# A change to a kernel

A Trainium2 kernel in raw Bass. Each change is traced through the code before it is run; then its result is given, and at the end why.

## The inputs

From the reference program:

~~~python
kernel_name = 'mk_dlrm_tower_d1_rec_r8_15f584'
~~~

The reference program's inputs, by name, type and shape:

~~~text
dense_ctx: float32 [512, 16]
ids: int32 [512, 32]
tbl_0: float32 [1000, 256]
tbl_1: float32 [12500, 256]
tbl_2: float32 [1250, 256]
tbl_3: float32 [1250, 256]
tbl_4: float32 [1250, 256]
tbl_5: float32 [1000, 256]
tbl_6: float32 [12500, 256]
tbl_7: float32 [12500, 256]
tbl_8: float32 [1000, 256]
tbl_9: float32 [1000, 256]
tbl_10: float32 [1250, 256]
tbl_11: float32 [1250, 256]
tbl_12: float32 [12500, 256]
tbl_13: float32 [1000, 256]
tbl_14: float32 [1250, 256]
tbl_15: float32 [12500, 256]
tbl_16: float32 [12500, 256]
tbl_17: float32 [1000, 256]
tbl_18: float32 [1250, 256]
tbl_19: float32 [1000, 256]
tbl_20: float32 [12500, 256]
tbl_21: float32 [12500, 256]
tbl_22: float32 [1000, 256]
tbl_23: float32 [1250, 256]
tbl_24: float32 [1250, 256]
tbl_25: float32 [1000, 256]
tbl_26: float32 [1250, 256]
tbl_27: float32 [1000, 256]
tbl_28: float32 [1000, 256]
tbl_29: float32 [1000, 256]
tbl_30: float32 [1000, 256]
tbl_31: float32 [1250, 256]
W_top1: float32 [512, 512]
b_top1: float32 [512]
W_top2: float32 [512, 256]
b_top2: float32 [256]
W_top3: float32 [256, 1]
~~~

## The kernel

This version passes the check below.

~~~python
from contextlib import ExitStack
import numpy as np
import concourse.bass as bass
from concourse import mybir
F32 = mybir.dt.float32
F32R = mybir.dt.float32r
I32 = mybir.dt.int32
ALU = mybir.AluOpType
ACT = mybir.ActivationFunctionType
P = 128
Q = 32
QUADS = P // Q
N_FIELDS = 32
LOOKED_UP = 6
GATHERED = N_FIELDS - LOOKED_UP
PER_GATHER = 4
SAMPLES = P // PER_GATHER
GROUP = QUADS
GROUPS = SAMPLES // GROUP
OWN_GATHERS = GATHERED // PER_GATHER
SHARED = GATHERED % PER_GATHER
SHARERS = P // (SAMPLES * SHARED)
GATHERS = OWN_GATHERS + 1, OWN_GATHERS
FILLS = [2] * (OWN_GATHERS // 2) + [1], [2] * (OWN_GATHERS // 2)
LAST_FILLS = [1] * OWN_GATHERS
LAST_SAMPLES = SAMPLES // 2
LAST_FIELDS = P // LAST_SAMPLES
BLOCK = 128
BATCHES = BLOCK // SAMPLES
AT_ONCE = 2
FIRST = 8
SIDE = FIRST - 1
JJ = (N_FIELDS - FIRST) // QUADS
OWN_ROWS = FIRST + JJ
SIDE_PLACES = (OWN_ROWS, 0, JJ - 1), (OWN_ROWS + FIRST, JJ - 1, SIDE)
KEEP = 8
ROWS = 14
TABLES = 2
TABLE_IDS = 4
ONE_HOTS = 8
AHEAD = 4
WARM_UP = 9
FIRST_IDS = 4
LAST_QUADS = range(2), range(2, QUADS)
COPIED_BY_ACT = 0, 3
TURNED_BY_ACT = 0, 1, 3
FILLS_BEHIND = {6: (0, 1, 2), 9: (3, 4, 5), 11: (6, 7, 8), 14: (9, 10, 11), 17: (12, 13, 14), 20: (15, 16, 17),
                23: (18, 19)}
EARLY = 20
PAUSED_FOR_LOOKUPS, PAUSED_FOR_PRODUCTS = 15, 18
FIRST_WEIGHTS = 14
KEPT_IN = {0: (2, 3), 1: (4, 5), 2: (6, 7), 3: (8,), 4: (9,), 5: (10,), 6: (11,), 7: (12,), 8: (13,), 9: (14,),
           10: (15,)}
FILLS_IN = [1, 2, 1, 2, 2, 3, 2, 3, 3, 2, 3, 2, 3, 4, 6]
ROUNDS = len(FILLS_IN)
LAYER1_IN = {5: (0, [3, 4, 5, 6, 7]), 9: (1, [3, 4, 5, 6, 7]), 13: (2, [3, 4, 5, 6, 7])}
LAYER1_BEHIND = {4: (0, [0, 1, 2]), 8: (1, [0, 1, 2]), 12: (2, [0, 1, 2])}
RELU1_IN = {5: 0, 9: 1, 13: 2}
LAYER2_IN = {6: 0, 10: 1}
LAYER3_IN = {7: 0, 11: 1}
FOUND_BANKS = [(2, 3), (0, 1)] * 3
PRODUCTS_FREE = 5
def build_tower(nc, table, first_ids, ids, small_tables, small_ids, dense, w1, w2, b2, w3, out):
    D = table.shape[1]
    DC = D // P
    B = out.shape[1]
    NB = B // BLOCK
    NM = NB * BATCHES
    H1, H2 = w1.shape[2], w2.shape[2]
    N1, N2 = H1 // P, H2 // P
    KR, CHUNKS = small_tables.shape[1:3]
    TWOS = LOOKED_UP * CHUNKS // 2
    NG = sum(GATHERS) * NM // SHARERS
    NF = sum(len(fills) for fills in FILLS) * NM // SHARERS + len(LAST_FILLS) - len(FILLS[1])
    assert DC == 2 and KR == P and N_FIELDS == Q and SHARERS == 2 and KEEP % SHARERS == 0
    assert NF == EARLY + sum(FILLS_IN) and ROUNDS == NM - 1
    with ExitStack() as ctx:
        def sb(name, shape, dt=F32):
            return ctx.enter_context(nc.sbuf_tensor(name, shape, dt))
        def sem(name):
            return ctx.enter_context(nc.semaphore(name))
        first_sb = sb("first_sb", [P, CHUNKS + 2 * FIRST_IDS], I32)
        chunk_rows_sb = first_sb[:, 0:CHUNKS].bitcast(F32)
        first_gather_ids = first_sb[:, CHUNKS:].rearrange("p (h i) -> p h i", h=2)
        ids_sb = sb("ids_sb", [P, 2 * (NG - FIRST_IDS)], I32)
        gather_ids = ids_sb[:].rearrange("p (h i) -> p h i", h=2)
        row_ids = sb("row_ids", [P, NG], I32)
        ident = sb("ident", [P, P])
        small_ids_sb = sb("small_ids_sb", [KR, TABLE_IDS, B], I32)
        with nc.sbuf_tensor("low", [KR, TABLES, CHUNKS, D], F32R) as low:
            pass
        small_sb = sb("small_sb", [KR, TABLES, CHUNKS, D])
        high = sb("high", [KR, TABLES, CHUNKS, D], F32R)
        with nc.sbuf_tensor("flipped", [P, BATCHES, P], F32) as flipped, nc.sbuf_tensor("h2", [P, N2, BLOCK], F32) as h2:
            pass
        one_hot = sb("one_hot", [KR, ONE_HOTS, B], F32R)
        kept = sb("kept", [P, DC, B, LOOKED_UP])
        rows = sb("rows", [P, ROWS, D])
        xt = sb("xt", [P, KEEP, DC, SAMPLES, N_FIELDS])
        pairs = sb("pairs", [P, 2, SIDE + JJ, BLOCK])
        own_pairs = pairs[:, :, SIDE:, :]
        w1_sb = sb("w1_sb", [P, JJ, H1])
        w2_sb = sb("w2_sb", [P, N1, H2])
        w3_sb = sb("w3_sb", [P, N2])
        b2_sb = sb("b2_sb", [P, N2])
        h1 = sb("h1", [P, 2, N1, BLOCK])
        y = sb("y", [1, B])
        xt_ps = [ctx.enter_context(nc.psum_tensor(f"xt_ps{n}", [P, 512], F32)) for n in range(3)]
        banks = [ctx.enter_context(nc.psum_tensor(f"bank{n}", [P, 512], F32)) for n in range(5)]
        dots_ps = [bank[:, 0:GROUPS * AT_ONCE * Q].rearrange("p (g j) -> p g j", g=GROUPS) for bank in banks[2:4]]
        l1_ps = [[bank[:, n * BLOCK:(n + 1) * BLOCK] for n in range(N1)] for bank in (banks[4], banks[0])]
        l2_ps = [banks[1][:, n * BLOCK:(n + 1) * BLOCK] for n in range(N2)]
        l3_ps = banks[1][0:1, N2 * BLOCK:(N2 + 1) * BLOCK]
        flip_ps = [bank[:, 0:P] for bank in (banks[0], banks[4], banks[0], banks[3])]
        turn_ps = [bank[:, P:2 * P] for bank in (banks[0], banks[4], banks[0], banks[3])]
        last_l2_ps = [bank[:, 0:BLOCK] for bank in (xt_ps[2], xt_ps[0])]
        last_l3_ps = xt_ps[1][0:1, 0:BLOCK]
        first_ids_in = sem("first_ids_in")
        ids_in = sem("ids_in")
        first_chunk_in = sem("first_chunk_in")
        small_in = [[sem(f"small_in{k}_{c}") for c in range(0, CHUNKS, 2)] for k in range(TABLES)]
        small_ids_in = [sem(f"small_ids_in{k}") for k in range(TABLE_IDS)]
        no_pairs_zeroed = sem("no_pairs_zeroed")
        sides_moved_act = sem("sides_moved_act")
        sides_moved_dve = sem("sides_moved_dve")
        sides_in = [sem(f"sides_in{b}") for b in range(NB - 1)]
        last_sides_in = [sem(f"last_sides_in{m}") for m in range(BATCHES)]
        dense_in = [sem(f"dense_in{n}") for n in range(2)]
        w1_in = sem("w1_in")
        w2_in = sem("w2_in")
        biases_in = sem("biases_in")
        ident_zeroed = sem("ident_zeroed")
        ident_set = sem("ident_set")
        ids_ready = sem("ids_ready")
        high_ready = sem("high_ready")
        low_ready = sem("low_ready")
        one_hot_ready = sem("one_hot_ready")
        chunk_used = sem("chunk_used")
        found_kept = sem("found_kept")
        last_kept_dve = sem("last_kept_dve")
        gathered = [sem(f"gathered{n}") for n in range(ROWS)]
        transposed = sem("transposed")
        xt_act = sem("xt_act")
        xt_dve = sem("xt_dve")
        kept_act = sem("kept_act")
        kept_dve = sem("kept_dve")
        dots_half_done = sem("dots_half_done")
        dots_done = sem("dots_done")
        moved_act = sem("moved_act")
        moved_dve = sem("moved_dve")
        l1_done = sem("l1_done")
        h1_ready = sem("h1_ready")
        flip_done = sem("flip_done")
        flip_copied_act = sem("flip_copied_act")
        flip_copied_dve = sem("flip_copied_dve")
        turned = sem("turned")
        last_h1_act = sem("last_h1_act")
        last_h1_dve = sem("last_h1_dve")
        l2_done = sem("l2_done")
        h2_ready = sem("h2_ready")
        l3_done = sem("l3_done")
        y_ready = sem("y_ready")
        stored = sem("stored")
        def fills_of(n):
            return FILLS[n % SHARERS] if n < NM - 1 else LAST_FILLS
        def first_fill(n):
            return sum(len(fills_of(m)) for m in range(n))
        def batch_fill(f):
            n = next(m for m in range(NM) if f < first_fill(m + 1))
            return n, f - first_fill(n)
        def fill_gathers(f):
            n, u = batch_fill(f)
            first = sum(GATHERS[m % SHARERS] for m in range(n)) + sum(fills_of(n)[:u])
            return range(first, first + fills_of(n)[u])
        def by_dve(f):
            return f >= EARLY and f % 3 == 0 or f == NF - 1
        def moved_fills(f):
            on_dve = sum(by_dve(g) for g in range(f + 1))
            return f + 1 - on_dve, on_dve
        def shared(f):
            n, u = batch_fill(f)
            return n % SHARERS == 0 and u == len(FILLS[0]) - 1
        def shared_places(f):
            return xt_ps[f % 3][:, 0:DC * P].rearrange("d (b c r) -> d c b r", b=SHARERS, c=DC)
        def fill_parts(f):
            n, u = batch_fill(f)
            if shared(f):
                to = xt[:, n % KEEP:n % KEEP + SHARERS, :, :, GATHERED - SHARED:GATHERED]
                return (to.rearrange("d b c s f -> d (b c s) f"),
                        xt_ps[f % 3][:, 0:DC * P].rearrange("d (r f) -> d r f", f=SHARED))
            if n == NM - 1:
                h, t = divmod(u, OWN_GATHERS // 2)
                to = xt[:, n % KEEP, :, h * LAST_SAMPLES:(h + 1) * LAST_SAMPLES, t * LAST_FIELDS:(t + 1) * LAST_FIELDS]
                return to, xt_ps[f % 3][:, 0:DC * P].rearrange("d (c s f) -> d c s f", c=DC, f=LAST_FIELDS)
            at, fields = PER_GATHER * sum(fills_of(n)[:u]), PER_GATHER * fills_of(n)[u]
            to = xt[:, n % KEEP, :, :, at:at + fields]
            bank = xt_ps[f % 3][:, 0:DC * SAMPLES * fields]
            return (to.rearrange("d c s (t f) -> d (c s) t f", f=PER_GATHER),
                    bank.rearrange("d (t r f) -> d r t f", r=DC * SAMPLES, f=PER_GATHER))
        def kept_parts(n):
            return (xt[:, n % KEEP, :, :, GATHERED:], kept[:, :, n * SAMPLES:(n + 1) * SAMPLES, :])
        def highs(two):
            return two + 2
        def kept_before(k, d):
            uses = [DC * e + c for e in range(k) for c in range(DC) if FOUND_BANKS[e][c] == FOUND_BANKS[k][d]]
            return uses[-1] + 1 if uses else 0
        def kept_of(tables):
            return DC * tables
        def fills_in(r):
            return range(EARLY + sum(FILLS_IN[:r]), EARLY + sum(FILLS_IN[:r + 1]))
        def round_of(f):
            return next(r for r in range(ROUNDS) if f in fills_in(r))
        def source_of(n, s, n_rows, column, n_columns):
            at = s % AT_ONCE * Q + column
            return dots_ps[n % 2][Q * s:Q * s + n_rows, :, at:at + n_columns].rearrange("i g j -> i j g")
        def places(n, s):
            b, at = divmod(n * SAMPLES, BLOCK)
            return b % 2, slice(at + s * GROUPS, at + (s + 1) * GROUPS)
        def side_move(n, s):
            half, samples = places(n, s)
            return pairs[0:OWN_ROWS, half, :, samples], source_of(n, s, OWN_ROWS, 1, SIDE + JJ)
        def moves(n, s):
            half, samples = places(n, s)
            for q in range(1, QUADS):
                yield own_pairs[Q * q:Q * (q + 1), half, :, samples], source_of(n, s, Q, FIRST + q * JJ, JJ)
        def turned_parts(m):
            return (h1[:, (NB - 1) % 2, :, m * SAMPLES:(m + 1) * SAMPLES],
                    turn_ps[m].rearrange("p (k m) -> p k m", k=N1))
        def dve_quads(n):
            return range(3) if n < NM - 2 else LAST_QUADS[0]
        def act_quads(n):
            return range(len(dve_quads(n)), QUADS)
        block = ctx.enter_context(nc.Block())
        @block.sync
        def _(sp):
            sp.dma_start(first_sb[:], first_ids).then_inc(first_ids_in, 16)
            def load_dense(b):
                sp.dma_start(own_pairs[OWN_ROWS:OWN_ROWS + dense.shape[0], b % 2, 0, :],
                             dense[:, b * BLOCK:(b + 1) * BLOCK]).then_inc(dense_in[b % 2], 16)
            for k in range(LOOKED_UP):
                if k >= TABLE_IDS:
                    sp.wait_ge(one_hot_ready, (k - TABLE_IDS + 1) * CHUNKS)
                if k:
                    sp.dma_start(small_ids_sb[:, k % TABLE_IDS, :], small_ids[:, k, :].to_broadcast([KR, B])
                                 ).then_inc(small_ids_in[k % TABLE_IDS], 16)
                for c in range(0, CHUNKS, 2):
                    if k >= TABLES:
                        sp.wait_ge(chunk_used, (k - TABLES) * CHUNKS + c + 2)
                    first = c
                    if k == 0 and c == 0:
                        sp.dma_start(small_sb[:, 0, 0, :], small_tables[0][:, 0, :]).then_inc(first_chunk_in, 16)
                        first = 1
                    sp.dma_start(small_sb[:, k % TABLES, first:c + 2, :],
                                 small_tables[k][:, first:c + 2, :]).then_inc(small_in[k % TABLES][c // 2], 16)
                    if k == 0 and c == 0:
                        sp.dma_start(ids_sb[:], ids).then_inc(ids_in, 16)
                if k == 1:
                    for to, source in ((b2_sb, b2), (w3_sb, w3)):
                        sp.dma_start(to[:], source).then_inc(biases_in, 16)
                    sp.wait_ge(no_pairs_zeroed, 1)
                    load_dense(0)
                    load_dense(1)
            for j in range(JJ):
                sp.wait_ge(transposed, FIRST_WEIGHTS + j)
                sp.dma_start(w1_sb[:, j, :], w1[:, j, :]).then_inc(w1_in, 16)
            sp.dma_start(w2_sb[:], w2).then_inc(w2_in, 16)
            def place_sides(b, samples, into):
                for row, first, last in SIDE_PLACES:
                    sp.dma_start(own_pairs[row:row + FIRST, b % 2, 1:1 + last - first, samples],
                                 pairs[0:FIRST, b % 2, first:last, samples]).then_inc(into, 16)
            for b in range(NB):
                if b >= 2:
                    sp.wait_ge(l1_done, N1 * (b - 1))
                    load_dense(b)
                if b < NB - 1:
                    sp.wait_ge(sides_moved_act, BATCHES * (b + 1))
                    sp.wait_ge(sides_moved_dve, BATCHES * (b + 1))
                    place_sides(b, slice(0, BLOCK), sides_in[b])
            for m in range(BATCHES):
                sp.wait_ge(sides_moved_act, BATCHES * (NB - 1) + m + 1)
                sp.wait_ge(sides_moved_dve, BATCHES * (NB - 1) + m + 1)
                place_sides(NB - 1, slice(m * SAMPLES, (m + 1) * SAMPLES), last_sides_in[m])
            sp.wait_ge(y_ready, NB)
            sp.dma_start(out, y[:]).then_inc(stored, 16)
            sp.wait_ge(stored, 16)
        @block.gpsimd
        def _(pool):
            nc.gpsimd.memset(ident[:], 0.0).then_inc(ident_zeroed, 1)
            pool.wait_ge(ident_zeroed, 1)
            nc.gpsimd.affine_select(out=ident[:], in_=ident[:], compare_op=ALU.not_equal, fill=1.0, base=0,
                                    pattern=[[-1, P]], channel_multiplier=1).then_inc(ident_set, 1)
            pool.wait_ge(ids_ready, 1)
            for f in range(NF):
                if fill_gathers(f)[-1] >= ROWS:
                    e = next(e for e in range(f) if fill_gathers(f)[-1] - ROWS in fill_gathers(e))
                    pool.wait_ge(transposed, e + 1)
                    if e >= PAUSED_FOR_LOOKUPS:
                        pool.wait_ge(chunk_used, LOOKED_UP * CHUNKS)
                    if e >= PAUSED_FOR_PRODUCTS:
                        pool.wait_ge(dots_half_done, 1)
                    if e >= EARLY:
                        pool.wait_ge(dots_half_done, round_of(e) + 2)
                for i in fill_gathers(f):
                    if i == FIRST_IDS:
                        pool.wait_ge(ids_ready, 2)
                    nc.gpsimd.indirect_dma_start(
                        rows[:, i % ROWS, :], None, table, bass.IndirectOffsetOnAxis(ap=row_ids[:, i:i + 1], axis=0)
                    ).then_inc(gathered[i % ROWS], 16)
        @block.vector
        def _(dve):
            nc.vector.memset(own_pairs[0:Q], 0.0).then_inc(no_pairs_zeroed, 1)
            dve.wait_ge(first_ids_in, 16)
            nc.vector.tensor_tensor(row_ids[:, 0:FIRST_IDS], first_gather_ids[:, 0, :], first_gather_ids[:, 1, :],
                                    ALU.add).then_inc(ids_ready, 1)
            def prepare(two):
                for i in range(2 * two, 2 * two + 2):
                    k, c = divmod(i, CHUNKS)
                    if c == 0:
                        dve.wait_ge(small_ids_in[k % TABLE_IDS], 16 * (k // TABLE_IDS + 1))
                    if i >= ONE_HOTS:
                        dve.wait_ge(chunk_used, i - ONE_HOTS + 1)
                    nc.vector.tensor_scalar(one_hot[:, i % ONE_HOTS, :], small_ids_sb[:, k % TABLE_IDS, :],
                                            chunk_rows_sb[:, c:c + 1], None, ALU.is_equal).then_inc(one_hot_ready, 1)
                dve.wait_ge(high_ready, highs(two))
                k %= TABLES
                nc.vector.tensor_tensor(low[:, k, c - 1:c + 1, :], small_sb[:, k, c - 1:c + 1, :],
                                        high[:, k, c - 1:c + 1, :], ALU.subtract).then_inc(low_ready, 1)
            def take_xt(f):
                if by_dve(f):
                    dve.wait_ge(transposed, f + 1)
                    nc.vector.tensor_copy(*fill_parts(f)).then_inc(xt_dve, 1)
            def take_kept(n):
                if n % 2:
                    dve.wait_ge(found_kept, kept_of(LOOKED_UP) - 1)
                    dve.wait_ge(last_kept_dve, 1)
                    if n >= KEEP:
                        dve.wait_ge(dots_done, n - KEEP + 1)
                    nc.vector.tensor_copy(*kept_parts(n)).then_inc(kept_dve, 1)
            def move(n):
                dve.wait_ge(dots_done, n + 1)
                if n % BATCHES == 0 and n // BATCHES >= 2:
                    dve.wait_ge(l1_done, N1 * (n // BATCHES - 1))
                for s in dve_quads(n):
                    done = nc.vector.tensor_copy(*side_move(n, s))
                done.then_inc(sides_moved_dve, 1)
                for s in dve_quads(n):
                    for to, source in moves(n, s):
                        done = nc.vector.tensor_copy(to, source)
                done.then_inc(moved_dve, 1)
            def copy_flipped(m):
                dve.wait_ge(flip_done, m + 1)
                nc.vector.tensor_copy(flipped[:, m, :], flip_ps[m]).then_inc(flip_copied_dve, 1)
            for two in range(TWOS):
                prepare(two)
                if two == 0:
                    dve.wait_ge(ids_in, 16)
                    nc.vector.tensor_tensor(row_ids[:, FIRST_IDS:], gather_ids[:, 0, :], gather_ids[:, 1, :],
                                            ALU.add).then_inc(ids_ready, 1)
            dve.wait_ge(chunk_used, LOOKED_UP * CHUNKS)
            nc.vector.tensor_copy(kept[:, DC - 1, :, LOOKED_UP - 1], banks[FOUND_BANKS[LOOKED_UP - 1][DC - 1]][:]
                                  ).then_inc(last_kept_dve, 1)
            take_kept(1)
            for r in range(ROUNDS):
                if r:
                    move(r - 1)
                for n in KEPT_IN.get(r, ()):
                    take_kept(n)
                if r == ROUNDS - 1:
                    move(NM - 2)
                    dve.wait_ge(biases_in, 32)
                    dve.wait_ge(l2_done, (NB - 1) * N2)
                    for k in range(N2):
                        nc.vector.tensor_scalar(h2[:, k, :], l2_ps[k], b2_sb[:, k:k + 1], 0.0,
                                                ALU.add, ALU.max).then_inc(h2_ready, 1)
                for f in fills_in(r):
                    take_xt(f)
            move(NM - 1)
            copy_flipped(1)
            copy_flipped(2)
            dve.wait_ge(turned, 3)
            nc.vector.tensor_scalar(*turned_parts(2), 0.0, None, ALU.max).then_inc(last_h1_dve, 1)
            dve.wait_ge(l2_done, NB * N2)
            nc.vector.tensor_scalar(h2[:, N2 - 1, :], last_l2_ps[N2 - 1], b2_sb[:, N2 - 1:N2], 0.0,
                                    ALU.add, ALU.max).then_inc(h2_ready, 1)
        @block.scalar
        def _(act):
            act.dma_start(small_ids_sb[:, 0, :], small_ids[:, 0, :].to_broadcast([KR, B])).then_inc(small_ids_in[0], 16)
            def prepare(two):
                if two == 0:
                    act.wait_ge(first_chunk_in, 16)
                    nc.scalar.copy(high[:, 0, 0, :], small_sb[:, 0, 0, :]).then_inc(high_ready, 1)
                    act.wait_ge(small_in[0][0], 16)
                    nc.scalar.copy(high[:, 0, 1, :], small_sb[:, 0, 1, :]).then_inc(high_ready, 1)
                elif two < TWOS:
                    k, c = divmod(2 * two, CHUNKS)
                    act.wait_ge(small_in[k % TABLES][c // 2], 16 * (k // TABLES + 1))
                    k %= TABLES
                    nc.scalar.copy(high[:, k, c:c + 2, :], small_sb[:, k, c:c + 2, :]).then_inc(high_ready, 1)
            def keep_found(two):
                if 2 * (two + 1) % CHUNKS == 0:
                    k = 2 * two // CHUNKS
                    act.wait_ge(chunk_used, (k + 1) * CHUNKS)
                    for c in range(DC if k < LOOKED_UP - 1 else DC - 1):
                        nc.scalar.copy(kept[:, c, :, k], banks[FOUND_BANKS[k][c]][:]).then_inc(found_kept, 1)
            def take_xt(f):
                if not by_dve(f):
                    act.wait_ge(transposed, f + 1)
                    nc.scalar.copy(*fill_parts(f)).then_inc(xt_act, 1)
            def take_kept(n):
                if n % 2 == 0:
                    act.wait_ge(found_kept, kept_of(LOOKED_UP) - 1)
                    act.wait_ge(last_kept_dve, 1)
                    if n >= KEEP:
                        act.wait_ge(dots_done, n - KEEP + 1)
                    nc.scalar.copy(*kept_parts(n)).then_inc(kept_act, 1)
            def move(n):
                act.wait_ge(dots_done, n + 1)
                if n % BATCHES == 0 and n // BATCHES >= 2:
                    act.wait_ge(l1_done, N1 * (n // BATCHES - 1))
                for s in act_quads(n):
                    done = nc.scalar.copy(*side_move(n, s))
                done.then_inc(sides_moved_act, 1)
                for s in act_quads(n):
                    for to, source in moves(n, s):
                        done = nc.scalar.copy(to, source)
                done.then_inc(moved_act, 1)
            def relu1(b, of):
                act.wait_ge(l1_done, (b + 1) * N1)
                if b >= 2:
                    act.wait_ge(l2_done, (b - 1) * N2)
                nc.scalar.activation(h1[:, b % 2], of, ACT.Relu).then_inc(h1_ready, 1)
            def copy_flipped(m):
                act.wait_ge(flip_done, m + 1)
                nc.scalar.copy(flipped[:, m, :], flip_ps[m]).then_inc(flip_copied_act, 1)
            def relu_turned(m):
                act.wait_ge(turned, m + 1)
                nc.scalar.activation(*turned_parts(m), ACT.Relu).then_inc(last_h1_act, 1)
            def relu2(b, of, chunks):
                act.wait_ge(l2_done, b * N2 + chunks[-1] + 1)
                for k in chunks:
                    nc.scalar.activation(h2[:, k, :], of[k], ACT.Relu, bias=b2_sb[:, k:k + 1]).then_inc(h2_ready, 1)
            def keep_y(b, of):
                act.wait_ge(l3_done, b + 1)
                nc.scalar.copy(y[:, b * BLOCK:(b + 1) * BLOCK], of).then_inc(y_ready, 1)
            for two in range(AHEAD):
                prepare(two)
            for two in range(TWOS):
                prepare(two + AHEAD)
                keep_found(two)
                if two == TWOS - 1:
                    take_kept(0)
                for f in FILLS_BEHIND.get(two, ()):
                    take_xt(f)
            act.wait_ge(biases_in, 32)
            for r in range(ROUNDS):
                if r:
                    move(r - 1)
                for n in KEPT_IN.get(r, ()):
                    take_kept(n)
                if r in LAYER2_IN:
                    relu2(LAYER2_IN[r], l2_ps, range(N2))
                if r in LAYER3_IN:
                    keep_y(LAYER3_IN[r], l3_ps)
                if r in RELU1_IN:
                    b = RELU1_IN[r]
                    relu1(b, banks[4 if b % 2 == 0 else 0][:].rearrange("p (k m) -> p k m", k=N1))
                if r == ROUNDS - 1:
                    copy_flipped(0)
                    move(NM - 2)
                    relu_turned(0)
                for f in fills_in(r):
                    take_xt(f)
            keep_y(NB - 2, l3_ps)
            move(NM - 1)
            relu_turned(1)
            copy_flipped(3)
            relu_turned(3)
            relu2(NB - 1, last_l2_ps, range(N2 - 1))
            keep_y(NB - 1, last_l3_ps)
        @block.tensor
        def _(pe):
            def look_up(two):
                k = 2 * two // CHUNKS
                for part in (high, low):
                    for i in range(2 * two, 2 * two + 2):
                        c = i % CHUNKS
                        if part is high:
                            pe.wait_ge(one_hot_ready, i + 1)
                        if part is high and i < 2:
                            pe.wait_ge(high_ready, i + 1)
                        elif i % 2 == 0:
                            pe.wait_ge(*((high_ready, highs(two)) if part is high else (low_ready, two + 1)))
                        for d in range(DC):
                            if c == 0 and part is high and kept_before(k, d):
                                pe.wait_ge(found_kept, kept_before(k, d))
                            last = nc.tensor.matmul(
                                banks[FOUND_BANKS[k][d]][:], part[:, k % TABLES, c, d * P:(d + 1) * P],
                                one_hot[:, i % ONE_HOTS, :],
                                start=(c == 0 and part is high), stop=(c == CHUNKS - 1 and part is low))
                        if part is low:
                            last.then_inc(chunk_used, 1)
            def fill(f):
                if f >= 3:
                    on_act, on_dve = moved_fills(f - 3)
                    if by_dve(f - 3):
                        pe.wait_ge(xt_dve, on_dve)
                    else:
                        pe.wait_ge(xt_act, on_act)
                for t, i in enumerate(fill_gathers(f)):
                    pe.wait_ge(gathered[i % ROWS], 16 * (i // ROWS + 1))
                    for c in range(DC):
                        at = (DC * t + c) * P
                        to = shared_places(f)[:, c] if shared(f) else xt_ps[f % 3][:, at:at + P]
                        last = nc.tensor.transpose(to, rows[:, i % ROWS, c * P:(c + 1) * P], ident[:])
                last.then_inc(transposed, 1)
            def dots(half):
                n, h = divmod(half, 2)
                groups = range(h * GROUPS // 2, (h + 1) * GROUPS // 2)
                if half == 0:
                    pe.wait_ge(found_kept, kept_of(PRODUCTS_FREE))
                if groups[0] == 0 or n == NM - 1:
                    last_fill = first_fill(n + 1) - 1 if n < NM - 1 else first_fill(n) + (h + 1) * OWN_GATHERS // 2 - 1
                    on_act, on_dve = moved_fills(last_fill)
                    pe.wait_ge(xt_act, on_act)
                    if on_dve:
                        pe.wait_ge(xt_dve, on_dve)
                if groups[0] == 0:
                    if n % 2:
                        pe.wait_ge(kept_dve, n // 2 + 1)
                    else:
                        pe.wait_ge(kept_act, n // 2 + 1)
                    if n >= 2:
                        pe.wait_ge(moved_act, n - 1)
                        pe.wait_ge(moved_dve, n - 1)
                for g in groups:
                    for c in range(DC):
                        for s in range(0, GROUP, AT_ONCE):
                            at = g * GROUP + s
                            x = xt[:, n % KEEP, c, at:at + AT_ONCE, :].rearrange("d s f -> d (s f)")
                            quads = slice(s * Q, (s + AT_ONCE) * Q)
                            done = nc.tensor.matmul(dots_ps[n % 2][quads, g, :], x, x,
                                                    start=(c == 0), stop=(c == DC - 1))
                done.then_inc(dots_half_done if h == 0 else dots_done, 1)
            def layer1(b, n, columns, to):
                for j in columns:
                    done = nc.tensor.matmul(to, w1_sb[:, j, n * P:(n + 1) * P], own_pairs[:, b % 2, j, :],
                                            start=(j == 0), stop=(j == JJ - 1))
                if columns[-1] == JJ - 1:
                    done.then_inc(l1_done, 1)
            def pairs_complete(b):
                pe.wait_ge(moved_dve, BATCHES * (b + 1))
                pe.wait_ge(moved_act, BATCHES * (b + 1))
                pe.wait_ge(dense_in[b % 2], 16 * (b // 2 + 1))
                pe.wait_ge(sides_in[b], 16 * len(SIDE_PLACES))
            def flip_ready(m):
                b = NB - 1
                moved = BATCHES * b + m + 1
                pe.wait_ge(moved_dve, moved)
                pe.wait_ge(moved_act, moved)
                pe.wait_ge(last_sides_in[m], 16 * len(SIDE_PLACES))
                if m == 0:
                    pe.wait_ge(dense_in[b % 2], 16 * (b // 2 + 1))
                    pe.wait_ge(h1_ready, b - 1)
                elif m == 1:
                    pe.wait_ge(h1_ready, b)
                elif m == 2:
                    pe.wait_ge(last_h1_act, 1)
            def flip(m):
                flip_ready(m)
                flip_chunks(m, range(JJ))
            def flip_chunks(m, chunks):
                b = NB - 1
                for j in chunks:
                    for q in range(QUADS):
                        done = nc.tensor.matmul(flip_ps[m][Q * q:Q * (q + 1), :],
                                                own_pairs[:, b % 2, j, m * SAMPLES:(m + 1) * SAMPLES],
                                                w1_sb[:, j, q * P:(q + 1) * P], start=(j == 0), stop=(j == JJ - 1))
                if chunks[-1] == JJ - 1:
                    done.then_inc(flip_done, 1)
            def turn(m):
                if m in COPIED_BY_ACT:
                    pe.wait_ge(flip_copied_act, COPIED_BY_ACT.index(m) + 1)
                else:
                    pe.wait_ge(flip_copied_dve, m)
                nc.tensor.transpose(turn_ps[m], flipped[:, m, :], ident[:]).then_inc(turned, 1)
            def layer1_half(b, i):
                if i == 0:
                    pairs_complete(b)
                    if b == 0:
                        pe.wait_ge(w1_in, 16 * JJ)
                    if b == 1:
                        pe.wait_ge(found_kept, kept_of(LOOKED_UP) - 1)
                        pe.wait_ge(last_kept_dve, 1)
                    if b >= 2:
                        pe.wait_ge(h1_ready, b - 1)
                layer1(b, i // 2, range(i % 2 * JJ // 2, (i % 2 + 1) * JJ // 2), l1_ps[b % 2][i // 2])
            def layer2(b, n, k, to):
                done = nc.tensor.matmul(to[n], w2_sb[:, k, n * P:(n + 1) * P], h1[:, b % 2, k, :],
                                        start=(k == 0), stop=(k == N1 - 1))
                if k == N1 - 1:
                    done.then_inc(l2_done, 1)
            def last_layer2(n, samples):
                for k in range(N1):
                    done = nc.tensor.matmul(last_l2_ps[n][:, samples], w2_sb[:, k, n * P:(n + 1) * P],
                                            h1[:, (NB - 1) % 2, k, samples], start=(k == 0), stop=(k == N1 - 1))
                return done
            def layer3(b, to):
                pe.wait_ge(h2_ready, N2 * (b + 1))
                for k in range(N2):
                    last = nc.tensor.matmul(to, w3_sb[:, k:k + 1], h2[:, k, :], start=(k == 0), stop=(k == N2 - 1))
                last.then_inc(l3_done, 1)
            pe.wait_ge(ident_set, 1)
            def layer2_of(b):
                pe.wait_ge(h1_ready, b + 1)
                if b:
                    pe.wait_ge(y_ready, b)
                else:
                    pe.wait_ge(w2_in, 16)
                    pe.wait_ge(found_kept, kept_of(LOOKED_UP) - 1)
                    pe.wait_ge(last_kept_dve, 1)
                for n in range(N2):
                    for k in range(N1):
                        layer2(b, n, k, l2_ps)
            for _ in range(WARM_UP):
                nc.tensor.matmul(xt_ps[0][:, 0:P], ident[:], ident[:], start=True, stop=True)
            for two in range(TWOS):
                look_up(two)
                for f in FILLS_BEHIND.get(two, ()):
                    fill(f)
            for r in range(ROUNDS):
                dots(2 * r)
                dots(2 * r + 1)
                if r in LAYER2_IN:
                    layer2_of(LAYER2_IN[r])
                if r in LAYER3_IN:
                    layer3(LAYER3_IN[r], l3_ps)
                if r in LAYER1_IN:
                    b, halves = LAYER1_IN[r]
                    for i in halves:
                        layer1_half(b, i)
                if r == ROUNDS - 1:
                    flip(0)
                    layer2_of(NB - 2)
                    turn(0)
                for f in fills_in(r):
                    fill(f)
                    if f == NF - 2:
                        dots(2 * NM - 2)
                if r == ROUNDS - 1:
                    layer3(NB - 2, l3_ps)
                if r in LAYER1_BEHIND:
                    b, halves = LAYER1_BEHIND[r]
                    for i in halves:
                        layer1_half(b, i)
            dots(2 * NM - 1)
            flip(1)
            flip(2)
            turn(1)
            flip_ready(3)
            flip_chunks(3, range(JJ // 2))
            turn(2)
            flip_chunks(3, range(JJ // 2, JJ))
            early = slice(0, (BATCHES - 1) * SAMPLES)
            late = slice((BATCHES - 1) * SAMPLES, BLOCK)
            pe.wait_ge(last_h1_act, len(TURNED_BY_ACT) - 1)
            pe.wait_ge(last_h1_dve, BATCHES - len(TURNED_BY_ACT))
            last_layer2(0, early)
            turn(3)
            last_layer2(1, early)
            pe.wait_ge(last_h1_act, len(TURNED_BY_ACT))
            for n in range(N2):
                last_layer2(n, late).then_inc(l2_done, 1)
            layer3(NB - 1, last_l3_ps)
def kernel(**inputs):
    import concourse.bacc as bacc
    from concourse.bass_utils import run_bass_kernel_spmd
    a = {k: np.asarray(v) for k, v in inputs.items()}
    ids, dense = a["ids"], a["dense_ctx"]
    B, F = ids.shape
    nb, nm = B // BLOCK, B // SAMPLES
    tables = [a[f"tbl_{f}"] for f in range(F)]
    by_size = sorted(range(F), key=lambda f: -tables[f].shape[0])
    order = sorted(by_size[:GATHERED]) + sorted(by_size[GATHERED:])
    looked_up = order[GATHERED:]
    samples = np.arange(B).reshape(nm, GROUP, GROUPS).transpose(0, 2, 1).reshape(nm, SAMPLES)
    ids_m = ids[samples]
    gathered = order[:GATHERED]
    first_row = np.cumsum([0] + [tables[f].shape[0] for f in gathered[:-1]]).astype(np.int32)
    places = [(m, t * PER_GATHER) for m in range(nm - 1) for t in range(GATHERS[m % SHARERS])]
    per_gather = np.stack([ids_m[m:m + (1 if t < GATHERED - SHARED else SHARERS)][..., gathered[t:t + PER_GATHER]].reshape(P)
                           for m, t in places], axis=1)
    base = np.stack([np.resize(first_row[t:t + PER_GATHER], P) for m, t in places], axis=1)
    last = [(slice(h * LAST_SAMPLES, (h + 1) * LAST_SAMPLES), slice(t * LAST_FIELDS, (t + 1) * LAST_FIELDS))
            for h in range(2) for t in range(OWN_GATHERS // 2)]
    of_last = np.stack([ids_m[nm - 1][of][:, gathered[t]].reshape(P) for of, t in last], axis=1)
    per_gather = np.concatenate([per_gather, of_last], axis=1)
    base = np.concatenate([base, np.stack([np.resize(first_row[t], P) for of, t in last], axis=1)], axis=1)
    chunks = 8
    n_rows = tables[looked_up[0]].shape[0]
    kr = P
    assert n_rows <= kr * chunks and all(tables[f].shape[0] == n_rows for f in looked_up)
    filled = [np.pad(tables[f], ((0, kr * chunks - n_rows), (0, 0))) for f in looked_up]
    chunk_rows = np.arange(kr * chunks, dtype=np.float32).reshape(kr, chunks)
    W1 = a["W_top1"]
    H1 = W1.shape[1]
    row_of = np.zeros((F, F), np.int64)
    iu, ju = np.triu_indices(F, k=1)
    row_of[iu, ju] = row_of[ju, iu] = np.arange(len(iu))
    i, j = np.nonzero(np.triu(np.ones((F, F), np.int64), k=1))
    w1 = np.zeros((QUADS, Q, JJ, H1), W1.dtype)
    own = j >= FIRST
    of_pair = W1[row_of[np.array(order)[i], np.array(order)[j]]]
    w1[(j[own] - FIRST) // JJ, i[own], (j[own] - FIRST) % JJ] = of_pair[own]
    for row, first, last in SIDE_PLACES:
        here = (j > first) & (j <= last)
        w1[0, row + i[here], j[here] - first] = of_pair[here]
    w1[0, OWN_ROWS:OWN_ROWS + dense.shape[1], 0] = W1[len(iu):]
    w1[0, OWN_ROWS + dense.shape[1], 0] = a["b_top1"]
    arrays = {
        "table": np.concatenate([tables[f] for f in gathered], axis=0),
        "first_ids": np.concatenate([chunk_rows.view(np.int32), per_gather[:, :FIRST_IDS], base[:, :FIRST_IDS]], axis=1),
        "ids": np.concatenate([per_gather[:, FIRST_IDS:], base[:, FIRST_IDS:]], axis=1),
        "small_tables": np.stack([t.reshape(kr, chunks, -1) for t in filled]),
        "small_ids": ids_m[:, :, looked_up].reshape(B, LOOKED_UP).T[None],
        "dense": np.concatenate([dense.T, np.ones((1, B), dense.dtype)]),
        "w1": w1.reshape(P, JJ, H1),
        "w2": a["W_top2"].reshape(H1 // P, P, -1).transpose(1, 0, 2),
        "b2": a["b_top2"].reshape(-1, P).T,
        "w3": a["W_top3"].reshape(-1, P).T,
    }
    arrays = {k: np.ascontiguousarray(v) for k, v in arrays.items()}
    nc = bacc.Bacc("TRN2", target_bir_lowering=False, num_devices=1)
    args = [nc.dram_tensor(k, v.shape, mybir.dt.from_np(v.dtype), kind="ExternalInput").ap() for k, v in arrays.items()]
    args.append(nc.dram_tensor("out", (1, B), F32, kind="ExternalOutput").ap())
    build_tower(nc, *args)
    got = run_bass_kernel_spmd(nc, [arrays], core_ids=[0]).results[0]["out"]
    return got.reshape(B, 1)
~~~

## The check

Each version is built for the chip and then run in the instruction-level simulator with its race detector on. The run must end, and the outputs must be finite and agree with the reference within bounds. A version can fail by a data race, a semaphore race, a deadlock, NaN or inf, wrong values, a read of memory that it has not written, or a refusal by the build. The simulator fills memory that was never written with NaN and refuses most reads of bytes that still belong to an earlier tile.

## Change 1, to the kernel above

~~~diff
--- before.py
+++ after.py
@@ -14,6 +14,9 @@
 LOOKED_UP = 6
 GATHERED = N_FIELDS - LOOKED_UP
 PER_GATHER = 4
+TILES = 2
+TILE = P // TILES
+FIELDS_OF_TILE = PER_GATHER // TILES
 SAMPLES = P // PER_GATHER
 GROUP = QUADS
 GROUPS = SAMPLES // GROUP
@@ -105,16 +108,16 @@
         b2_sb = sb("b2_sb", [P, N2])
         h1 = sb("h1", [P, 2, N1, BLOCK])
         y = sb("y", [1, B])
-        xt_ps = [ctx.enter_context(nc.psum_tensor(f"xt_ps{n}", [P, 512], F32)) for n in range(3)]
-        banks = [ctx.enter_context(nc.psum_tensor(f"bank{n}", [P, 512], F32)) for n in range(5)]
+        xt_ps = ctx.enter_context(nc.psum_tensor("xt_ps", [P, 2, TILES, 512], F32))
+        banks = [ctx.enter_context(nc.psum_tensor(f"bank{n}", [P, 512], F32)) for n in range(4)]
         dots_ps = [bank[:, 0:GROUPS * AT_ONCE * Q].rearrange("p (g j) -> p g j", g=GROUPS) for bank in banks[2:4]]
-        l1_ps = [[bank[:, n * BLOCK:(n + 1) * BLOCK] for n in range(N1)] for bank in (banks[4], banks[0])]
+        l1_ps = [[bank[:, n * BLOCK:(n + 1) * BLOCK] for n in range(N1)] for bank in (banks[0], banks[0])]
         l2_ps = [banks[1][:, n * BLOCK:(n + 1) * BLOCK] for n in range(N2)]
         l3_ps = banks[1][0:1, N2 * BLOCK:(N2 + 1) * BLOCK]
-        flip_ps = [bank[:, 0:P] for bank in (banks[0], banks[4], banks[0], banks[3])]
-        turn_ps = [bank[:, P:2 * P] for bank in (banks[0], banks[4], banks[0], banks[3])]
-        last_l2_ps = [bank[:, 0:BLOCK] for bank in (xt_ps[2], xt_ps[0])]
-        last_l3_ps = xt_ps[1][0:1, 0:BLOCK]
+        flip_ps = [bank[:, 0:P] for bank in (banks[0], banks[2], banks[0], banks[3])]
+        turn_ps = [bank[:, P:2 * P] for bank in (banks[0], banks[2], banks[0], banks[3])]
+        last_l2_ps = [bank[:, 0:BLOCK] for bank in (xt_ps[:, 0, 0, :], xt_ps[:, 0, 1, :])]
+        last_l3_ps = xt_ps[0:1, 1, 0, 0:BLOCK]
         first_ids_in = sem("first_ids_in")
         ids_in = sem("ids_in")
         first_chunk_in = sem("first_chunk_in")
@@ -180,23 +183,31 @@
         def shared(f):
             n, u = batch_fill(f)
             return n % SHARERS == 0 and u == len(FILLS[0]) - 1
-        def shared_places(f):
-            return xt_ps[f % 3][:, 0:DC * P].rearrange("d (b c r) -> d c b r", b=SHARERS, c=DC)
+        def tiles_ps(f):
+            n, u = batch_fill(f)
+            width = FIELDS_OF_TILE * fills_of(n)[u]
+            return xt_ps[:, f % 2, :, 0:DC * SAMPLES * width].rearrange("d h (c s w) -> d h c s w", c=DC, w=width)
+        def last_ps(f):
+            n, u = batch_fill(f)
+            return xt_ps[:, (f - u + u // 2) % 2, u % 2, 0:DC * P]
+        def place_before(f):
+            n, u = batch_fill(f)
+            if n == NM - 1:
+                return f - 4 if u >= 4 else f - u - 2 + u // 2
+            return f - 2 if f >= 2 else None
         def fill_parts(f):
             n, u = batch_fill(f)
-            if shared(f):
-                to = xt[:, n % KEEP:n % KEEP + SHARERS, :, :, GATHERED - SHARED:GATHERED]
-                return (to.rearrange("d b c s f -> d (b c s) f"),
-                        xt_ps[f % 3][:, 0:DC * P].rearrange("d (r f) -> d r f", f=SHARED))
             if n == NM - 1:
                 h, t = divmod(u, OWN_GATHERS // 2)
                 to = xt[:, n % KEEP, :, h * LAST_SAMPLES:(h + 1) * LAST_SAMPLES, t * LAST_FIELDS:(t + 1) * LAST_FIELDS]
-                return to, xt_ps[f % 3][:, 0:DC * P].rearrange("d (c s f) -> d c s f", c=DC, f=LAST_FIELDS)
+                return to, last_ps(f).rearrange("d (c s f) -> d c s f", c=DC, f=LAST_FIELDS)
+            source = tiles_ps(f).rearrange("d h c s w -> d h (c s) w")
+            if shared(f):
+                to = xt[:, n % KEEP:n % KEEP + SHARERS, :, :, GATHERED - SHARED:GATHERED]
+                return to.rearrange("d b c s f -> d b (c s) f"), source
             at, fields = PER_GATHER * sum(fills_of(n)[:u]), PER_GATHER * fills_of(n)[u]
             to = xt[:, n % KEEP, :, :, at:at + fields]
-            bank = xt_ps[f % 3][:, 0:DC * SAMPLES * fields]
-            return (to.rearrange("d c s (t f) -> d (c s) t f", f=PER_GATHER),
-                    bank.rearrange("d (t r f) -> d r t f", r=DC * SAMPLES, f=PER_GATHER))
+            return to.rearrange("d c s (h w) -> d h (c s) w", h=TILES), source
         def kept_parts(n):
             return (xt[:, n % KEEP, :, :, GATHERED:], kept[:, :, n * SAMPLES:(n + 1) * SAMPLES, :])
         def highs(two):
@@ -463,7 +474,7 @@
                     keep_y(LAYER3_IN[r], l3_ps)
                 if r in RELU1_IN:
                     b = RELU1_IN[r]
-                    relu1(b, banks[4 if b % 2 == 0 else 0][:].rearrange("p (k m) -> p k m", k=N1))
+                    relu1(b, banks[0][:].rearrange("p (k m) -> p k m", k=N1))
                 if r == ROUNDS - 1:
                     copy_flipped(0)
                     move(NM - 2)
@@ -499,19 +510,28 @@
                                 start=(c == 0 and part is high), stop=(c == CHUNKS - 1 and part is low))
                         if part is low:
                             last.then_inc(chunk_used, 1)
-            def fill(f):
-                if f >= 3:
-                    on_act, on_dve = moved_fills(f - 3)
-                    if by_dve(f - 3):
+            def place_free(f):
+                before = place_before(f)
+                if before is not None:
+                    on_act, on_dve = moved_fills(before)
+                    if by_dve(before):
                         pe.wait_ge(xt_dve, on_dve)
                     else:
                         pe.wait_ge(xt_act, on_act)
+            def fill(f):
+                place_free(f)
                 for t, i in enumerate(fill_gathers(f)):
                     pe.wait_ge(gathered[i % ROWS], 16 * (i // ROWS + 1))
                     for c in range(DC):
-                        at = (DC * t + c) * P
-                        to = shared_places(f)[:, c] if shared(f) else xt_ps[f % 3][:, at:at + P]
-                        last = nc.tensor.transpose(to, rows[:, i % ROWS, c * P:(c + 1) * P], ident[:])
+                        here = slice(c * P, (c + 1) * P)
+                        if f >= first_fill(NM - 1):
+                            last = nc.tensor.transpose(last_ps(f)[:, here], rows[:, i % ROWS, here], ident[:])
+                            continue
+                        columns = slice(t * FIELDS_OF_TILE, (t + 1) * FIELDS_OF_TILE)
+                        for h in range(TILES):
+                            tile = slice(h * TILE, (h + 1) * TILE)
+                            last = nc.tensor.transpose(tiles_ps(f)[:, h, c, :, columns], rows[tile, i % ROWS, here],
+                                                       ident[tile, tile])
                 last.then_inc(transposed, 1)
             def dots(half):
                 n, h = divmod(half, 2)
@@ -560,9 +580,10 @@
                 pe.wait_ge(last_sides_in[m], 16 * len(SIDE_PLACES))
                 if m == 0:
                     pe.wait_ge(dense_in[b % 2], 16 * (b // 2 + 1))
-                    pe.wait_ge(h1_ready, b - 1)
+                    pe.wait_ge(h1_ready, b)
                 elif m == 1:
-                    pe.wait_ge(h1_ready, b)
+                    pe.wait_ge(moved_dve, NM - 1)
+                    pe.wait_ge(moved_act, NM - 1)
                 elif m == 2:
                     pe.wait_ge(last_h1_act, 1)
             def flip(m):
@@ -588,11 +609,10 @@
                     pairs_complete(b)
                     if b == 0:
                         pe.wait_ge(w1_in, 16 * JJ)
-                    if b == 1:
                         pe.wait_ge(found_kept, kept_of(LOOKED_UP) - 1)
                         pe.wait_ge(last_kept_dve, 1)
-                    if b >= 2:
-                        pe.wait_ge(h1_ready, b - 1)
+                    if b:
+                        pe.wait_ge(h1_ready, b)
                 layer1(b, i // 2, range(i % 2 * JJ // 2, (i % 2 + 1) * JJ // 2), l1_ps[b % 2][i // 2])
             def layer2(b, n, k, to):
                 done = nc.tensor.matmul(to[n], w2_sb[:, k, n * P:(n + 1) * P], h1[:, b % 2, k, :],
@@ -622,7 +642,7 @@
                     for k in range(N1):
                         layer2(b, n, k, l2_ps)
             for _ in range(WARM_UP):
-                nc.tensor.matmul(xt_ps[0][:, 0:P], ident[:], ident[:], start=True, stop=True)
+                nc.tensor.matmul(xt_ps[:, 0, 0, 0:P], ident[:], ident[:], start=True, stop=True)
             for two in range(TWOS):
                 look_up(two)
                 for f in FILLS_BEHIND.get(two, ()):
@@ -686,10 +706,20 @@
     ids_m = ids[samples]
     gathered = order[:GATHERED]
     first_row = np.cumsum([0] + [tables[f].shape[0] for f in gathered[:-1]]).astype(np.int32)
-    places = [(m, t * PER_GATHER) for m in range(nm - 1) for t in range(GATHERS[m % SHARERS])]
-    per_gather = np.stack([ids_m[m:m + (1 if t < GATHERED - SHARED else SHARERS)][..., gathered[t:t + PER_GATHER]].reshape(P)
-                           for m, t in places], axis=1)
-    base = np.stack([np.resize(first_row[t:t + PER_GATHER], P) for m, t in places], axis=1)
+    columns = []
+    for m in range(nm - 1):
+        at = 0
+        for gathers in FILLS[m % SHARERS]:
+            if at == GATHERED - SHARED:
+                columns.append((ids_m[m:m + SHARERS, :, gathered[at:]], first_row[at:]))
+            else:
+                for t in range(gathers):
+                    of = [[at + (h * gathers + t) * FIELDS_OF_TILE + f for f in range(FIELDS_OF_TILE)] for h in range(TILES)]
+                    columns.append((np.stack([ids_m[m][:, np.array(gathered)[tile]] for tile in of]),
+                                    np.stack([np.tile(first_row[tile], (SAMPLES, 1)) for tile in of])))
+            at += PER_GATHER * gathers
+    per_gather = np.stack([of.reshape(P) for of, first in columns], axis=1)
+    base = np.stack([np.resize(first, P) for of, first in columns], axis=1)
     last = [(slice(h * LAST_SAMPLES, (h + 1) * LAST_SAMPLES), slice(t * LAST_FIELDS, (t + 1) * LAST_FIELDS))
             for h in range(2) for t in range(OWN_GATHERS // 2)]
     of_last = np.stack([ids_m[nm - 1][of][:, gathered[t]].reshape(P) for of, t in last], axis=1)
~~~

### Trace

**Step 1. The hunks in order.**
- Constants: `TILES = 2`, `TILE = 64`, `FIELDS_OF_TILE = 2`.
- PSUM: `xt_ps` becomes one `[P, 2, TILES, 512]` tensor; `banks` shrinks from five to four. `l1_ps`, `flip_ps`, `turn_ps`, `last_l2_ps` and `last_l3_ps` move off `banks[4]` and the old `xt_ps` list.
- `tiles_ps`, `last_ps`, `place_before` are new; `shared_places` goes; `fill_parts` has new views.
- `relu1` reads `banks[0]` always.
- `place_free`/`fill`: half-height transposes, new reuse distance.
- `flip_ready`: m=0 waits `h1_ready` at b; m=1 waits `moved_*` at NM-1.
- `layer1_half`: kept waits move to b=0; `h1_ready` at b for b≥1.
- Warm-up target renamed.
- Host: new gather id order.

**Step 2. PSUM space and stale names.** `xt_ps` takes 2·2·512·4 = 8192 bytes, four banks, and `banks` takes four more. Eight of eight are used, which fits. `banks[4]` remains nowhere: `FOUND_BANKS` names 0 to 3, `relu1` was edited, and every `xt_ps` use carries four indices.

**Step 3. Host order against device order.** For m=0, u=0, gathers=2, t=1, the fields are (h·2+1)·2+f, so 2,3 for h=0 and 6,7 for h=1. The stack has shape [2,32,2], so partition = 64h + 2s + f. The device transposes `rows[tile, ...]` into `tiles_ps(f)[:, h, c, :, columns]` with columns 2..4 of width 4. The copy sends (h, w) to field 4h+w, giving 2,3 and 6,7. They agree.

For the shared fill, `at` is 8·3 = 24, and `ids_m[m:m+2, :, gathered[24:]]` has order (b, s, f); h serves as b, and the destination is `"d b c s f -> d b (c s) f"` at fields 24..26. `np.resize` of the two first rows alternates correctly. The column count is 8·7+7·6 = 98, plus 6 for the last batch, which equals NG = 104.

**Step 4. Are the transposes legal?** `in_` is [64,128] starting at partition 0 or 64, the identity slice `ident[tile, tile]` is [64,64] on the same partitions, and the output is [128, 32, 2], 64 columns. The diagonal block is itself an identity. Output is fp32, so the Trainium skill's two-slot hazard for 1- and 2-byte transposes does not arise. Stepped fp32 output only costs speed. A three-dimensional output was already used through `shared_places(f)[:, c]`.

**Step 5. Can two row tiles collide in a bank?** The Trainium skill's PSUM page says that different row tiles must not write one bank at once. Index h selects the bank: rows 0–63 write only `[.., h=0]` and rows 64–127 only `[.., h=1]`. Warm-up and last-batch transposes use all 128 rows, so they share row groups with either half and are not separate row tiles. The question closes on `tiles_ps(f)[:, h, ...]`.

`last.then_inc(transposed, 1)` sits on the h=1 transpose. The TensorEngine page states matmuls complete in program order, also when tiles run concurrently, so h=0 is covered.

**Step 6. The copies.** Source per bank is 2·32·w: 256 columns at w=4, 128 at w=2. The c and s strides merge (32w and w in PSUM; 1024 and 32 in `xt`). Each side is partition plus three dims; h steps 512 elements within the same partition. One instruction reads two banks, which the advanced-details page permits.

**Step 7. Reuse of xt banks.** NM=16, NF=59, `first_fill(15)` = 53. Fills 0 and 1 wait for nothing; fill 2 waits for copy 0, same pair 0; fill 30 waits for copy 28, pair 0. Last batch:
- 53: pair (53)%2=1, bank h0, before 51 (pair 1).
- 54: pair 1, h1, before 54-1-2 = 51.
- 55: (55-2+1)%2=0, h0, before 52; 56: pair 0, h1, before 52.
- 57: 55%2=1, h0, before 53; 58: pair 1, h1, before 54.

All match. `moved_fills(before)` gives the count on the engine that copied it. Fill 51 is a DVE one (51%3=0), so `xt_dve` is used. Neighbouring copies by ACT and DVE read different banks: 53 reads (1,0), 54 reads (1,1).

**Step 8. Does the tighter distance deadlock?** At two=6, PE issues fills 0,1,2; fill 2 needs copy 0. ACT reaches `take_xt(0)` after `prepare(10)`, whose DMA needs `chunk_used` 6, already reached, since look_up(6) brings 14. At two=11, `keep_found(11)` needs `chunk_used` 24, which PE raised before fill 6. At two=23, `take_kept(0)` needs chunk 48 and DVE's last copy, both available before fills 18,19.

In a middle round, r=5, ACT does move(4), then take_kept(10), then relu1(0), then the fills. PE has done dots and LAYER1_IN before its fills, so each ACT wait is already fed. In r=14 ACT needs `flip_done` 1, dots_done 15 and `turned` 1 before copy 53; PE issues all of them before the fills. DVE needs l2_done 6, which comes from `layer2_of(2)` before the fills. No cycle.

**Step 9. Layer 1 in bank 0 only.** b=0 starts behind r=4 and waits found_kept 11 and last_kept_dve, so the lookups' bank 0 has been copied out. It finishes in r=5; between, PE writes bank 3 only, so no start flag clears the open half. relu1(0) in r=5 raises h1_ready to 1. b=1, in r=8, waits h1_ready 1; b=2, in r=12, waits 2, raised in r=9. Groups n are closed one after another, so a later start does no harm.

**Step 10. Flips.** flip(0) uses bank 0 and waits `h1_ready, b` = 3, raised by relu1(2) in r=13, which precedes. flip(1) now uses bank 2, where dots for n=14 lie. Could move(14) still be reading? `pe.wait_ge(moved_dve, NM - 1)` and its ACT twin require 15 moves, n=0..14; side copies come before that increment on the same strict queue. Both engines do move(14) in r=14 without waiting for flip(1). dots(31) writes bank 3. turn(1) waits for the copy, and nothing writes bank 2 after it. flip(2) in bank 0 keeps its wait on `last_h1_act`; flip(3) in bank 3 waits for 16 moves.

**Step 11. Last layers in xt banks.** `last_l2_ps` sits in (0,0) and (0,1), last read by copies 55 and 56; `last_l3_ps` in (1,0), read by copy 57. dots(31) waits `moved_fills(58)` on both engines, so every copy is done before `last_layer2`. Early and late columns are separate closed groups.

**Step 12. Weighing.** No fault was found. The riskiest new access is flip(1) writing bank 2 behind move(14); `pe.wait_ge(moved_act, NM - 1)` with its DVE twin closes it. A residual doubt is the builder's view of half-height transposes and two-bank copies, which nothing printed forbids. The forecast is a pass.

Verdict before the run: it passes the check (chance of passing: 87 in 100).

### Result

The version passed the check.

## Why change 1 passed

A near version failed with a data race:

~~~text
PsumBankConflict: PSUM bank conflict (core 0): Activation READ(xt_ps) and the earlier PE WRITE(xt_ps) both use PSUM bank 0, partitions 0-31, and nothing orders them: the earlier instruction is PE instruction #80 and engine Activation is only synchronized with PE instructions through #73.
Prior Instruction I-1479 :  PE Matmult out=[dt.float32@xt_ps_set+386:[[1024, 128], [4, 32], [1, 2]]] in=[dt.float32@ident_set:[[128, 64], [1, 64]], dt.float32@rows_set+896:[[3584, 64], [1, 128]]] start_tensor_calc=True stop_tensor_calc=True is_transpose=True tile_size=(64, 128) tile_position=(0, 0) 
[cut]
~~~

From that version to this one (the hunks that bear on the fault; 4 others are left out):

~~~diff
--- before.py
+++ after.py
@@ -18,5 +18,4 @@
 TILE = P // TILES
 FIELDS_OF_TILE = PER_GATHER // TILES
-HALF_BANK = 256
 SAMPLES = P // PER_GATHER
 GROUP = QUADS
@@ -110,15 +109,14 @@
         h1 = sb("h1", [P, 2, N1, BLOCK])
         y = sb("y", [1, B])
-        xt_ps = ctx.enter_context(nc.psum_tensor("xt_ps", [P, TILES, 512], F32))
-        last_xt_ps = ctx.enter_context(nc.psum_tensor("last_xt_ps", [P, 512], F32))
-        banks = [ctx.enter_context(nc.psum_tensor(f"bank{n}", [P, 512], F32)) for n in range(5)]
+        xt_ps = ctx.enter_context(nc.psum_tensor("xt_ps", [P, 2, TILES, 512], F32))
+        banks = [ctx.enter_context(nc.psum_tensor(f"bank{n}", [P, 512], F32)) for n in range(4)]
         dots_ps = [bank[:, 0:GROUPS * AT_ONCE * Q].rearrange("p (g j) -> p g j", g=GROUPS) for bank in banks[2:4]]
-        l1_ps = [[bank[:, n * BLOCK:(n + 1) * BLOCK] for n in range(N1)] for bank in (banks[4], banks[0])]
+        l1_ps = [[bank[:, n * BLOCK:(n + 1) * BLOCK] for n in range(N1)] for bank in (banks[0], banks[0])]
         l2_ps = [banks[1][:, n * BLOCK:(n + 1) * BLOCK] for n in range(N2)]
         l3_ps = banks[1][0:1, N2 * BLOCK:(N2 + 1) * BLOCK]
-        flip_ps = [bank[:, 0:P] for bank in (banks[0], banks[4], banks[0], banks[3])]
-        turn_ps = [bank[:, P:2 * P] for bank in (banks[0], banks[4], banks[0], banks[3])]
-        last_l2_ps = [bank[:, 0:BLOCK] for bank in (last_xt_ps, xt_ps[:, 0, :])]
-        last_l3_ps = xt_ps[0:1, 1, 0:BLOCK]
+        flip_ps = [bank[:, 0:P] for bank in (banks[0], banks[2], banks[0], banks[3])]
+        turn_ps = [bank[:, P:2 * P] for bank in (banks[0], banks[2], banks[0], banks[3])]
+        last_l2_ps = [bank[:, 0:BLOCK] for bank in (xt_ps[:, 0, 0, :], xt_ps[:, 0, 1, :])]
+        last_l3_ps = xt_ps[0:1, 1, 0, 0:BLOCK]
         first_ids_in = sem("first_ids_in")
         ids_in = sem("ids_in")
@@ -189,15 +187,13 @@
             n, u = batch_fill(f)
             width = FIELDS_OF_TILE * fills_of(n)[u]
-            at = f % 2 * HALF_BANK
-            return xt_ps[:, :, at:at + DC * SAMPLES * width].rearrange("d h (c s w) -> d h c s w", c=DC, w=width)
+            return xt_ps[:, f % 2, :, 0:DC * SAMPLES * width].rearrange("d h (c s w) -> d h c s w", c=DC, w=width)
         def last_ps(f):
             n, u = batch_fill(f)
-            bank, at = (xt_ps[:, 0, :], u % 2 * HALF_BANK) if u // 2 == 1 else (last_xt_ps, u % 2 * HALF_BANK)
-            return bank[:, at:at + DC * P]
+            return xt_ps[:, (f - u + u // 2) % 2, u % 2, 0:DC * P]
         def place_before(f):
             n, u = batch_fill(f)
-            if n == NM - 1 and u < 2 or f < 2:
-                return None
-            return f - (4 if n == NM - 1 and u >= 4 else 2 + (2 if n == NM - 1 else 0))
+            if n == NM - 1:
+                return f - 4 if u >= 4 else f - u - 2 + u // 2
+            return f - 2 if f >= 2 else None
         def fill_parts(f):
             n, u = batch_fill(f)
~~~

The likeliest place to break is PE's run-ahead: fill f+1 is written while the copy of fill f is still reading. `xt_ps[:, f % 2, :, ...]` over `[P, 2, TILES, 512]` gives successive fills separate bank pairs, and `return f - 2 if f >= 2 else None` makes PE wait for the copy that last read the pair it reuses.

The near version gave successive fills two halves of the same banks, through `at = f % 2 * HALF_BANK`. Its message names an output at offset 386 = 256 + 128 + 2: an odd fill, c=1, t=1, in the h=0 bank. Nine warm-up matmuls, seven lookups of eight and fill 0's eight transposes make 73; PE #80 is then the seventh transpose of fill 1. So the pair is likely the copy of fill 0, synchronized through #73, against fill 1. The bytes are disjoint, but the bank is shared and fill 1 has no wait. The deciding rule, in the message and in the Trainium skill's PSUM page, is per bank and 32-partition quadrant, not per byte.

The kernel before the change was protected by one bank per fill, `xt_ps[f % 3]`, with a wait on fill f-3. The last batch keeps the rule: 53 and 54 wait for copy 51, 55 and 56 for 52, 57 for 53, 58 for 54.

The trace in hindsight. The forecast was right. Step 7 decided it, by following each fill to its bank pair and the copy waited for; step 5 closed the separate matter of row tiles. Recounted: 98 + 6 = 104 gathers, 59 fills, `first_fill(15)` = 53, and the six last-batch places all agree.

Step 12 ranked flip(1) in bank 2 as riskiest, while the near run points to neighbouring fills, which step 7 had closed. The pass settles, for the build and simulator, the doubt about half-height transposes and two-bank copies. Step 5's words that full-height transposes "are not separate row tiles" are an inference; behaviour on the chip is not run.

To carry over. When a change alters how successive PE outputs share PSUM, map each buffer to its bank and check that the writer waits for the last reader of that bank, since disjoint columns of one bank give no protection.
